# A change to a kernel

A Trainium2 kernel in Tile. Each change is traced through the code before it is run; then its result is given, and at the end why.

## The inputs

From the reference program:

~~~python
kernel_name = 'mk_adj_ffn_d1_adj_256_4eeb09'
def setup_inputs(seed: int = 0):
    np.random.seed(seed)
    _w = jnp.asarray
    def _rec_inputs():
        import jax
        import jax.numpy as jnp
        _gk = jax.random.key(seed)
        x = -0.001003 + 1 * jax.random.normal(jax.random.fold_in(_gk, 1), (3327, 256), jnp.float32)
        _w = (1.0 + jnp.arange(3327, dtype=jnp.float32)) ** -0.5
        _w = _w / _w.mean()
        _pij = jnp.clip(0.00240457 * _w[:, None] * _w[None, :], 0.0, 1.0)
        _a = jax.random.uniform(jax.random.fold_in(_gk, 2), (3327, 3327)) < _pij
        _a = jnp.logical_or(_a, jnp.eye(3327, dtype=bool))
        _af = _a.astype(jnp.float32)
        adj = _af
        return x, adj
    x, adj = _rec_inputs()
    def _L0_gnn_setup():
        import jax, jax.numpy as jnp
        import numpy as np
        N = 6144
        H = 4
        D = 64
        IN_F = 256
        OUT_F = 256
        ALPHA = 0.2
        LN_EPS = 1e-05
        ADJ_P = 0.005
        key = jax.random.key(seed)
        k1, k2, k3, k4 = jax.random.split(key, 4)
        x = jax.random.normal(k1, (N, IN_F), dtype=jnp.float32)
        u = jax.random.uniform(k2, (N, N))
        adj = (u < ADJ_P).astype(jnp.float32)
        adj = jnp.maximum(adj, jnp.eye(N, dtype=jnp.float32))
        lim_W = 1.414 * np.sqrt(6.0 / (IN_F + OUT_F))
        W = jax.random.uniform(k3, (IN_F, OUT_F), minval=-lim_W, maxval=lim_W, dtype=jnp.float32)
        lim_a = 1.414 * np.sqrt(6.0 / (2 * D + 1))
        a = jax.random.uniform(k4, (2 * D, 1), minval=-lim_a, maxval=lim_a, dtype=jnp.float32)
        gamma = jnp.ones((OUT_F,), dtype=jnp.float32)
        beta = jnp.zeros((OUT_F,), dtype=jnp.float32)
        return {'x': x, 'adj': adj, 'W': W, 'a': a, 'gamma': gamma, 'beta': beta}
    _L0_gnn_all = _L0_gnn_setup()
    _L0_gnn_in = {k: v for k, v in _L0_gnn_all.items() if k in ('W', 'a', 'gamma', 'beta', )}
    del _L0_gnn_all
    def _L0_ffn_setup():
        import jax, jax.numpy as jnp
        import numpy as np
        D_MODEL = 256
        N_EXPERTS = 16
        HIDDEN = 512
        SCALE = 0.02
        key = jax.random.key(seed)
        ks = jax.random.split(key, 5)
        x = jax.random.normal(ks[0], (4, 8192, D_MODEL), dtype=jnp.float32)
        gate_w = jax.random.normal(ks[1], (D_MODEL, N_EXPERTS), dtype=jnp.float32) * SCALE
        gate_b = jnp.zeros((N_EXPERTS,), dtype=jnp.float32)
        w1 = jax.random.normal(ks[2], (N_EXPERTS, D_MODEL, HIDDEN), dtype=jnp.float32) * SCALE
        w2 = jax.random.normal(ks[3], (N_EXPERTS, D_MODEL, HIDDEN), dtype=jnp.float32) * SCALE
        w3 = jax.random.normal(ks[4], (N_EXPERTS, HIDDEN, D_MODEL), dtype=jnp.float32) * SCALE
        return {'x': x, 'gate_w': gate_w, 'gate_b': gate_b, 'w1': w1, 'w2': w2, 'w3': w3}
    _L0_ffn_all = _L0_ffn_setup()
    _L0_ffn_in = {k: v for k, v in _L0_ffn_all.items() if k in ('gate_w', 'gate_b', 'w1', 'w2', 'w3', )}
    del _L0_ffn_all
    return {
        "x": x,
        "adj": adj,
        "L0_gnn_W": _L0_gnn_in["W"],
        "L0_gnn_a": _L0_gnn_in["a"],
        "L0_gnn_gamma": _L0_gnn_in["gamma"],
        "L0_gnn_beta": _L0_gnn_in["beta"],
        "L0_ffn_gate_w": _L0_ffn_in["gate_w"],
        "L0_ffn_gate_b": _L0_ffn_in["gate_b"],
        "L0_ffn_w1": _L0_ffn_in["w1"],
        "L0_ffn_w2": _L0_ffn_in["w2"],
        "L0_ffn_w3": _L0_ffn_in["w3"],
    }
~~~

## The kernel

This version passes the check below. Lines that stand in the diff are not repeated here, as marked.

~~~python
from contextlib import ExitStack
import concourse.bass as bass
import concourse.tile as tile
from concourse import mybir
from concourse._compat import with_exitstack
from concourse.masks import make_identity
F32 = mybir.dt.float32
FR = mybir.dt.float32r
BF = mybir.dt.bfloat16
AF = mybir.ActivationFunctionType
ALU = mybir.AluOpType
AX = mybir.AxisListType
P = 128
N = 3327
NT = 26
NP = NT * P
D = 256
H = 4
DH = 64
NE = 16
HID = 512
KC = D // P
JC = HID // P
GT = 4
GROUPS = [list(range(t, min(t + GT, NT))) for t in range(0, NT, GT)]
NG = len(GROUPS)
ALPHA = 0.2
EPS = 1e-5
# ... lines 29 to 36 stand in the diff
U32 = mybir.dt.uint32
@with_exitstack
# ... lines 39 to 60 stand in the diff
    gb_bc = row_broadcast(gate_b, NE, "gb_bc")
    gw_sb = const.tile([P, KC, NE], F32, name="gw_sb")
    nc.scalar.dma_start(gw_sb, gate_w.rearrange("(k p) e -> p k e", p=P))
    ident = const.tile([P, P], F32, name="ident")
    make_identity(nc, ident)
    ones = const.tile([P, P], BF, name="ones")
    nc.vector.memset(ones, 1.0)
    neg_half = const.tile([P, GT], F32, name="neg_half")
    nc.vector.memset(neg_half, -0.5)
    number = const.tile([P, NE], F32, name="number")
    nc.gpsimd.iota(number, pattern=[[1, NE]], base=0, channel_multiplier=0, allow_small_or_imprecise_dtypes=True)
    before = const.tile([P, P], BF, name="before")
    nc.gpsimd.affine_select(before, ones, pattern=[[1, P]], base=0, channel_multiplier=-1,
# ... lines 74 to 117 stand in the diff
                st = tiny.tile([P, 6], F32, name="st", bufs=4)
                nc.vector.bn_stats(st, src[t])
                nc.vector.bn_aggr(mv[:, t, :], st)
            rs = tiny.tile([P, 2, GT], F32, name=f"rs_{name}")
            nc.vector.tensor_scalar(rs[:, 0, :T], mv[:, :T, 1], EPS, None, op0=ALU.add)
            nc.gpsimd.tensor_tensor(rs[:, 0, :T], rs[:, 0, :T], neg_half[:, :T], op=ALU.pow)
            nc.vector.scalar_tensor_tensor(rs[:, 1, :T], mv[:, :T, 0], -1.0, rs[:, 0, :T], op0=ALU.mult, op1=ALU.mult)
            return rs
# ... lines 126 to 140 stand in the diff
        def h_stage(g):
            tiles = GROUPS[g]
            T = len(tiles)
            hi = hpool.tile([P, T, D + 2], FR, name=f"hi{g}")
# ... lines 145 to 153 stand in the diff
                for k in range(KC):
                    nc.scalar.activation(xnt[:, k, :], pt[:, k, :], AF.Identity, accum_out=total[:, k, n:n + 1])
                ph = ps_mm.tile([P, D + H], F32, name="ph")
                for k in range(KC):
                    nc.tensor.matmul(ph, xnt[:, k, :], w_sb[:, k, :], start=(k == 0), stop=(k == KC - 1))
                nc.scalar.copy(hi[:, t, :D], ph[:, :D])
                nc.vector.tensor_tensor(lo[:, t, :], ph[:, :D], hi[:, t, :D].bitcast(F32), op=ALU.subtract)
                nc.vector.tensor_copy(er[:, n, :], ph[:, D:])
            nc.gpsimd.tensor_tensor(X[g], X[g], beta_bc[:, None, :].to_broadcast([P, T, D]), op=ALU.add)
            HI.append(hi)
            LO.append(lo)
        on_off = hpool.tile([P, 2, NT, H], F32, name="on_off")
        csum = hpool.tile([P, D], F32, name="csum")
        def row_terms():
            nc.vector.scalar_tensor_tensor(er, er, ALPHA, er, op0=ALU.mult, op1=ALU.max)
            top = tiny.tile([P, NT, H], F32, name="top", bufs=1)
            nc.vector.tensor_scalar(top, er, NEG, None, op0=ALU.max)
            nc.vector.tensor_tensor(on_off[:, 0], er, top, op=ALU.subtract)
            nc.vector.tensor_scalar(on_off[:, 1], top, -1.0, NEG, op0=ALU.mult, op1=ALU.add)
            nc.vector.tensor_scalar(on_off, on_off, -150.0, None, op0=ALU.max)
            nc.scalar.activation(on_off, on_off, AF.Exp)
            sums = tiny.tile([P, KC], F32, name="sums", bufs=1)
            nc.vector.tensor_reduce(sums, total, AX.X, ALU.add)
            wide = work.tile([P, KC, P], F32, name="xnt")
            nc.vector.tensor_copy(wide, sums[:, :, None].to_broadcast([P, KC, P]))
            pc = ps_mm.tile([P, D + H], F32, name="ph")
            for k in range(KC):
                nc.tensor.matmul(pc[:, :D], wide[:, k, :], w_sb[:, k, :D], start=(k == 0), stop=(k == KC - 1))
            nc.scalar.copy(csum, pc[:, :D])
        def finish(g, agg):
            tiles = GROUPS[g]
            T = len(tiles)
            def heads(ap):
                return ap[:, :, None].to_broadcast([P, T, H])
            deg = heads(agg[:, :T, D])
            c = tiny.tile([P, 2, T, H], F32, name=f"c{T}")
            den = tiny.tile([P, 2, T, H], F32, name=f"den{T}")
            for i, kind in enumerate((float(N), 0.0)):
                nc.vector.scalar_tensor_tensor(c[:, i], deg, kind, on_off[:, i, tiles[0]:tiles[0] + T, :],
                                               op0=ALU.is_equal, op1=ALU.max)
            nc.vector.tensor_tensor(den[:, 0], c[:, 0], deg, op=ALU.mult)
            nc.vector.scalar_tensor_tensor(den[:, 1], deg, float(N), c[:, 1], op0=ALU.subtract, op1=ALU.mult)
            nc.vector.tensor_sub(den[:, 0], den[:, 0], den[:, 1])
# ... lines 197 to 203 stand in the diff
            yield
            wide = [P, T * H, DH]
            hv = hp[:, :T, :].rearrange("p t (h d) -> p (t h) d", h=H)
            av = agg[:, :T, :D]
            for t in range(T):
                at = agg[:, t, :D].rearrange("p (h d) -> p h d", h=H)
                nc.vector.tensor_tensor(at, at, c[:, 0, t, :, None].to_broadcast([P, H, DH]), op=ALU.mult)
            nc.vector.tensor_add(hp[:, :T, :], hp[:, :T, :], av)
            rs = moments([hp[:, t, :] for t in range(T)], T, "hp")
            yield
            for t in range(T):
                normalize(hp[:, t, :], hp[:, t, :], rs, t)
            nc.vector.tensor_tensor(hp[:, :T, :], hp[:, :T, :], gamma_bc[:, None, :].to_broadcast([P, T, D]), op=ALU.mult)
            nc.vector.tensor_add(X[g], X[g], hp[:, :T, :])
            r0 = tiles[0] * P
            nc.sync.dma_start(out[r0:r0 + T * P, :].rearrange("(t p) d -> p t d", p=P), X[g])
            yield
# ... lines 221 to 227 stand in the diff
            for t in range(T):
                pt = transposed(pay[:, t, :D])
                nc.scalar.copy(xt[:, t], pt)
            yield
            pl = ps_mm.tile([P, D + H], F32, name="ph")
            for t in range(T):
                for k in range(KC):
                    nc.tensor.matmul(pl[:, t * NE:(t + 1) * NE], xt[:, t, k, :], gw_sb[:, k, :],
                                     start=(k == 0), stop=(k == KC - 1))
            lg = tiny.tile([P, T, NE], F32, name=f"lg{T}")
            nc.vector.tensor_tensor(lg, pl[:, :T * NE].rearrange("p (t e) -> p t e", e=NE),
                                    gb_bc[:, None, :].to_broadcast([P, T, NE]), op=ALU.add)
            best = tiny.tile([P, T, 8], F32, name=f"best{T}")
            who = tiny.tile([P, T, 8], U32, name=f"who{T}")
            for t in range(T):
                nc.vector.max(best[:, t, :], lg[:, t, :])
                nc.vector.max_index(who[:, t, :], best[:, t, :], lg[:, t, :])
            names = pay[:, :T, D + 2:D + 4]
            nc.vector.tensor_copy(names, who[:, :, :2])
            hot = tiny.tile([P, T, 2, NE], F32, name=f"hot{T}")
            both = tiny.tile([P, T, NE], BF, name=f"both{T}")
            nc.vector.tensor_tensor(hot, number[:, None, None, :].to_broadcast([P, T, 2, NE]),
                                    names[:, :, :, None].to_broadcast([P, T, 2, NE]), op=ALU.is_equal)
            nc.vector.tensor_add(both, hot[:, :, 0, :], hot[:, :, 1, :])
            yield
            pl = ps_mm.tile([P, D + H], F32, name="ph")
            bv = both.rearrange("p t e -> p (t e)")
            nc.tensor.matmul(pl[:, :T * NE], before, bv, start=True, stop=False)
# ... lines 256 to 261 stand in the diff
            gap = tiny.tile([P, 2, T], F32, name=f"gap{T}")
            nc.vector.tensor_sub(gap[:, 0], best[:, :, 1], best[:, :, 0])
            nc.scalar.activation(gap[:, 0], gap[:, 0], AF.Exp)
            nc.vector.tensor_scalar(gap[:, 1], gap[:, 0], 1.0, None, op0=ALU.add)
            nc.vector.reciprocal(pay[:, :T, D], gap[:, 1])
            nc.vector.tensor_mul(pay[:, :T, D + 1], pay[:, :T, D], gap[:, 0])
            nc.sync.dma_start(normed[r0:r0 + T * P, :].rearrange("(t p) d -> p t d", p=P), pay[:, :T, :])
            at = tiny.tile([P, T, NE], F32, name=f"at{T}")
            to = tiny.tile([P, T, 2], F32, name=f"to{T}")
# ... lines 271 to 277 stand in the diff
            nc.vector.tensor_copy(toi, to)
            nc.vector.tensor_single_scalar(split[:, 0], toi, P - 1, op=ALU.bitwise_and)
# ... lines 280 to 286 stand in the diff
                nc.vector.tensor_scalar(hr[:, i, :], piece.rearrange("p e t -> p (e t)"), cr[:, 1, t, k:k + 1],
                                        code[:, tiles[t]:tiles[t] + 1], op0=ALU.is_equal, op1=ALU.mult)
# ... lines 289 to 296 stand in the diff
            g, mg = STEPS[step]
            T, c0, ms = len(GROUPS[g]), GROUPS[g][0] * P, GROUPS[mg]
            M = len(ms)
            sg = stage.tile([P, GT, GT * P], F32, name="sg")
            mk = masks.tile([P, GT, GT * P], FR, name="mk")
            nc.sync.dma_start(
                sg[:, :M, :T * P],
# ... lines 304 to 320 stand in the diff
            T, M = len(GROUPS[g]), len(GROUPS[mg])
            if g == 0 and mg + 1 < NG:
                if mg + 2 < NG:
                    load_x(mg + 2)
                h_stage(mg + 1)
# ... lines 326 to 449 stand in the diff
            for n in range(NT):
                for k in range(2):
                    i = nc.gpsimd.indirect_dma_start(
                        out=lists, out_offset=bass.IndirectOffsetOnAxis(ap=where[:, n, k:k + 1], axis=0),
                        in_=token[:, n:n + 1], in_offset=None)
# ... lines 455 to 472 stand in the diff
    import numpy as np
    import concourse.bacc as bacc
    from concourse.bass_utils import run_bass_kernel_spmd
    x = np.zeros((NP, D), np.float32)
    x[:N] = np.asarray(inputs["x"])
    adj_t = np.zeros((NP, NP), np.float32)
    adj_t[:N, :N] = np.asarray(inputs["adj"]).T
    host = {"x": x, "adj_t": adj_t}
    for name in _INS:
        host[name] = np.ascontiguousarray(inputs[_PRE + name])
    nc = bacc.Bacc("TRN2", target_bir_lowering=False, num_devices=1)
    arrays, args = {}, []
    for name, v in host.items():
        arrays[f"in_{name}"] = v
        args.append(nc.dram_tensor(f"in_{name}", v.shape, mybir.dt.from_np(v.dtype), kind="ExternalInput").ap())
    args.append(nc.dram_tensor("out_0", (NP, D), F32, kind="ExternalOutput").ap())
    with tile.TileContext(nc) as tc:
        gnn_moe(tc, *args)
    r = run_bass_kernel_spmd(nc, [arrays], core_ids=[0])
    return r.results[0]["out_0"][:N]
~~~

## The check

Each version is built for the chip and then run in the instruction-level simulator with its race detector on. The run must end, and the outputs must be finite and agree with the reference within bounds. A version can fail by a data race, a semaphore race, a deadlock, NaN or inf, wrong values, a read of memory that it has not written, or a refusal by the build. The simulator fills memory that was never written with NaN and refuses most reads of bytes that still belong to an earlier tile. Tile gives a tile its slot at its first write; tiles of one tag take their slots in the order in which the code first writes them, while other ready work may be reordered; a deadlock over slots is found when the kernel is built.

## Change 1, to the kernel above

~~~diff
--- before.py
+++ after.py
@@ -29,8 +29,13 @@
 NEG = -9000000000000000.0
 CAP = 512
 CT = CAP // P
-PIECES = -(-NP // CAP)
-LIST = PIECES * CAP
+EARLY = 2
+EARLY_GROUP = 4
+NL = NE + EARLY
+LIST = 4096
+NR = NE - EARLY
+ROOM = [384] * EARLY + [128] * EARLY + [512, 512, 480, 480, 448, 416, 416, 416, 416, 416, 416, 384, 384, 352]
+PIECES = -(-(NP - min(ROOM)) // CAP)
 ROW = D + 4
 NONE = float(1 << 20)
 I32 = mybir.dt.int32
@@ -39,22 +44,25 @@
 def gnn_moe(ctx: ExitStack, tc: tile.TileContext, x, adj_t, W, a, gamma, beta, gate_w, gate_b, w1, w2, w3, out):
     nc = tc.nc
     const = ctx.enter_context(tc.tile_pool(name="const", bufs=1))
-    wpool = ctx.enter_context(tc.tile_pool(name="wpool", bufs=2))
+    wpool = ctx.enter_context(tc.tile_pool(name="wpool", bufs=1))
     def row_broadcast(ap, size, name):
         t = const.tile([P, size], F32, name=name)
         nc.scalar.dma_start(t, bass.AP(tensor=ap.tensor, offset=ap.offset, ap=[[0, P], [1, size]]))
         return t
     X = []
-    def load_x(g):
+    def load_x(g, pieces=1):
         tiles = GROUPS[g]
-        xg = const.tile([P, len(tiles), D], F32, name=f"x{g}")
+        n = len(tiles)
+        xg = const.tile([P, n, D], F32, name=f"x{g}")
         r0 = tiles[0] * P
-        nc.sync.dma_start(xg, x[r0:r0 + len(tiles) * P, :].rearrange("(t p) d -> p t d", p=P))
+        rows = x[r0:r0 + n * P, :].rearrange("(t p) d -> p t d", p=P)
+        for i in range(0, n, n // pieces):
+            nc.sync.dma_start(xg[:, i:i + n // pieces, :], rows[:, i:i + n // pieces, :])
         X.append(xg)
-    load_x(0)
-    a_bc = row_broadcast(a, 2 * DH, "a_bc")
+    load_x(0, 4)
     w_sb = const.tile([P, KC, D + H], F32, name="w_sb")
     nc.scalar.dma_start(w_sb[:, :, :D], W.rearrange("(k p) d -> p k d", p=P))
+    a_bc = row_broadcast(a, 2 * DH, "a_bc")
     load_x(1)
     beta_bc = row_broadcast(beta, D, "beta_bc")
     gamma_bc = row_broadcast(gamma, D, "gamma_bc")
@@ -74,44 +82,75 @@
                             compare_op=ALU.is_gt, fill=0.0)
     token = const.tile([P, NT], I32, name="token")
     nc.gpsimd.iota(token, pattern=[[P, NT]], base=0, channel_multiplier=1)
-    base = const.tile([P, NE], F32, name="base")
-    nc.gpsimd.iota(base, pattern=[[LIST, NE]], base=0, channel_multiplier=0, allow_small_or_imprecise_dtypes=True)
+    base = const.tile([P, 2, NE], F32, name="base")
+    nc.gpsimd.iota(base, pattern=[[0, 2], [LIST, NE]], base=0, channel_multiplier=0,
+                   allow_small_or_imprecise_dtypes=True)
+    nc.gpsimd.iota(base[:, 1, :EARLY], pattern=[[LIST, EARLY]], base=NE * LIST, channel_multiplier=0,
+                   allow_small_or_imprecise_dtypes=True)
     column = const.tile([P, P], F32, name="column")
     nc.gpsimd.iota(column, pattern=[[1, P]], base=0, channel_multiplier=0, allow_small_or_imprecise_dtypes=True)
-    piece = const.tile([P, NE, CT], F32, name="piece")
-    nc.gpsimd.iota(piece, pattern=[[LIST // P, NE], [1, CT]], base=0, channel_multiplier=0,
+    piece = const.tile([P, NL, CT], F32, name="piece")
+    nc.gpsimd.iota(piece, pattern=[[LIST // P, NL], [1, CT]], base=0, channel_multiplier=0,
                    allow_small_or_imprecise_dtypes=True)
     code = const.tile([P, NT], F32, name="code")
     nc.gpsimd.iota(code, pattern=[[P, NT]], base=1, channel_multiplier=1, allow_small_or_imprecise_dtypes=True)
-    listed = const.tile([P, NE, CT], F32, name="listed")
+    listed = const.tile([P, NL, CT], F32, name="listed")
     nc.vector.memset(listed, 0.0)
-    index = const.tile([P, NE, CT], I32, name="index")
+    index = [const.tile([P, EARLY, CT], I32, name="index0"), const.tile([P, EARLY, CT], I32, name="index1"),
+             const.tile([P, NR, CT], I32, name="index2")]
+    count = const.tile([P, NL], F32, name="count")
+    expert = const.tile([P, NL], F32, name="expert")
+    nc.gpsimd.iota(expert[:, :2 * EARLY], pattern=[[0, 2], [1, EARLY]], base=0, channel_multiplier=0,
+                   allow_small_or_imprecise_dtypes=True)
+    behind = const.tile([P, NL], F32, name="behind")
+    for k in range(2):
+        nc.gpsimd.iota(behind[:, k * EARLY:(k + 1) * EARLY], pattern=[[LIST, EARLY]], base=k * NE * LIST,
+                       channel_multiplier=0, allow_small_or_imprecise_dtypes=True)
+    room = const.tile([P, NL], F32, name="room")
+    for i, n in enumerate(ROOM):
+        nc.gpsimd.memset(room[:, i:i + 1], float(n))
+    table = const.tile([P, 3, NL], I32, name="table")
     where = const.tile([P, NT, 2], I32, name="where")
     tot = const.tile([P, NE], BF, name="tot")
     nc.vector.memset(tot, 0.0)
-    chunks = const.tile([P, NE], I32, name="chunks")
     more = const.tile([P, 1], I32, name="more")
-    a_sum = const.tile([P, DH], F32, name="a_sum")
-    nc.vector.tensor_add(a_sum, a_bc[:, :DH], a_bc[:, DH:])
     normed = tc.dram_tile([NP, ROW], F32, name="normed")
     WE = {}
-    def load_expert(e):
-        t1 = wpool.tile([P, KC, HID], F32, name="w1e")
-        t2 = wpool.tile([P, KC, HID], F32, name="w2e")
-        t3 = wpool.tile([P, JC, D], F32, name="w3e")
-        nc.sync.dma_start(t1, w1[e].rearrange("(k p) h -> p k h", p=P))
-        nc.sync.dma_start(t2, w2[e].rearrange("(k p) h -> p k h", p=P))
-        nc.sync.dma_start(t3, w3[e].rearrange("(j p) o -> p j o", p=P))
-        WE[e] = (t1, t2, t3)
+    def load_expert(pool, e):
+        t1 = pool.tile([P, KC, HID], F32, name="w1e")
+        t2 = pool.tile([P, KC, HID], F32, name="w2e")
+        t3 = pool.tile([P, JC, D], F32, name="w3e")
+        at = bass.ds(e, 1)
+        nc.sync.dma_start(t1, w1[at].rearrange("o (k p) h -> p (o k) h", p=P))
+        nc.sync.dma_start(t2, w2[at].rearrange("o (k p) h -> p (o k) h", p=P))
+        nc.sync.dma_start(t3, w3[at].rearrange("o (j p) d -> p (o j) d", p=P))
+        return t1, t2, t3
+    work = ctx.enter_context(tc.tile_pool(name="work", bufs=2))
+    tiny = ctx.enter_context(tc.tile_pool(name="tiny", bufs=2))
+    small = ctx.enter_context(tc.tile_pool(name="small", bufs=4))
+    XE = [const.tile([P, CT, ROW], F32, name=f"xe{i}") for i in range(3)]
+    for xe in XE:
+        nc.gpsimd.memset(xe, 0.0)
+    ps_agg = ctx.enter_context(tc.tile_pool(name="ps_agg", bufs=4, space=bass.MemoryType.PSUM))
+    ps_tr = ctx.enter_context(tc.tile_pool(name="ps_tr", bufs=2, space=bass.MemoryType.PSUM))
+    ps_mm = ctx.enter_context(tc.tile_pool(name="ps_mm", bufs=2, space=bass.MemoryType.PSUM))
+    DUE = {4: [0, 4, 22, 36, 46, 84, 92, 112, 132], 2: [0, 3, 14, 24, 32, 50, 58, 72, 84]}
+    PRODUCT = 0.238
+    now = 0
+    pending = []
+    def proceed(products):
+        nonlocal now
+        while pending and pending[0][0] <= now:
+            next(pending.pop(0)[3], None)
+        now += products
+    def begin_finish(g, agg):
+        pieces = finish(g, agg)
+        pending.extend((now + due, g, i, pieces) for i, due in enumerate(DUE[len(GROUPS[g])]))
+        pending.sort(key=lambda p: p[:3])
     with ExitStack() as gnn:
         hpool = gnn.enter_context(tc.tile_pool(name="hpool", bufs=1))
         stage = gnn.enter_context(tc.tile_pool(name="stage", bufs=3))
         masks = gnn.enter_context(tc.tile_pool(name="masks", bufs=3))
-        work = gnn.enter_context(tc.tile_pool(name="work", bufs=2))
-        tiny = gnn.enter_context(tc.tile_pool(name="tiny", bufs=2))
-        ps_agg = gnn.enter_context(tc.tile_pool(name="ps_agg", bufs=4, space=bass.MemoryType.PSUM))
-        ps_tr = gnn.enter_context(tc.tile_pool(name="ps_tr", bufs=2, space=bass.MemoryType.PSUM))
-        ps_mm = gnn.enter_context(tc.tile_pool(name="ps_mm", bufs=2, space=bass.MemoryType.PSUM))
         def moments(src, T, name):
             mv = tiny.tile([P, GT, 2], F32, name=f"mv_{name}")
             for t in range(T):
@@ -126,15 +165,18 @@
         def normalize(dst, src, rs, t):
             nc.scalar.activation(dst, src, AF.Identity, bias=rs[:, 1, t:t + 1], scale=rs[:, 0, t:t + 1])
         def transposed(src):
-            pt = ps_tr.tile([P, KC, P], F32, name="pt")
+            pt = ps_tr.tile([P, CAP], F32, name="pt")[:, :KC * P].rearrange("p (k q) -> p k q", k=KC)
             for k in range(KC):
                 nc.tensor.transpose(pt[:, k, :], src[:, k * P:(k + 1) * P], ident)
             return pt
-        for k in range(KC):
-            ha = work.tile([P, H, DH], F32, name="ha", bufs=1)
-            nc.vector.tensor_tensor(ha, w_sb[:, k, :D].rearrange("p (h d) -> p h d", h=H),
-                                    a_sum[:, None, :].to_broadcast([P, H, DH]), op=ALU.mult)
-            nc.vector.tensor_reduce(w_sb[:, k, D:], ha, AX.X, ALU.add)
+        def score_columns():
+            a_sum = tiny.tile([P, DH], F32, name="a_sum", bufs=1)
+            nc.vector.tensor_add(a_sum, a_bc[:, :DH], a_bc[:, DH:])
+            for k in range(KC):
+                ha = work.tile([P, H, DH], F32, name="ha", bufs=1)
+                nc.vector.tensor_tensor(ha, w_sb[:, k, :D].rearrange("p (h d) -> p h d", h=H),
+                                        a_sum[:, None, :].to_broadcast([P, H, DH]), op=ALU.mult)
+                nc.vector.tensor_reduce(w_sb[:, k, D:], ha, AX.X, ALU.add)
         HI, LO = [], []
         er = hpool.tile([P, NT, H], F32, name="er")
         total = hpool.tile([P, KC, NT], F32, name="total")
@@ -145,9 +187,12 @@
             lo = hpool.tile([P, T, D], FR, name=f"lo{g}")
             nc.gpsimd.memset(hi[:, :, D:].bitcast(F32), 1.0)
             rs = moments([X[g][:, t, :] for t in range(T)], T, "x")
+            if g == 0:
+                score_columns()
+            xns = work.tile([P, GT, ROW], F32, name="pay")
             for t in range(T):
                 n = tiles[t]
-                xn = work.tile([P, D], F32, name="xn")
+                xn = xns[:, t, :D]
                 normalize(xn, X[g][:, t, :], rs, t)
                 pt = transposed(xn)
                 xnt = work.tile([P, KC, P], F32, name="xnt")
@@ -197,7 +242,7 @@
             nc.vector.reciprocal(den[:, 1], den[:, 0])
             nc.vector.tensor_sub(c[:, 0], c[:, 0], c[:, 1])
             nc.vector.tensor_mul(c, c, den[:, 1:2].to_broadcast([P, 2, T, H]))
-            hp = work.tile([P, GT, D], F32, name="hp")
+            hp = work.tile([P, GT, D], F32, name="hp", bufs=1)
             for t in range(T):
                 for h in range(H):
                     nc.scalar.mul(hp[:, t, h * DH:(h + 1) * DH], csum[:, h * DH:(h + 1) * DH], c[:, 1, t, h:h + 1])
@@ -221,7 +266,7 @@
             rs = moments([X[g][:, t, :] for t in range(T)], T, "x1")
             yield
             pay = work.tile([P, GT, ROW], F32, name="pay")
-            xt = work.tile([P, GT, KC, P], F32, name="xt", bufs=1)
+            xt = work.tile([P, GT, KC, P], F32, name="xt")
             for t in range(T):
                 normalize(pay[:, t, :D], X[g][:, t, :], rs, t)
             yield
@@ -256,6 +301,7 @@
             for s in range(1, T):
                 nc.tensor.matmul(pl[:, s * NE:T * NE], ones, bv[:, :(T - s) * NE], start=False, stop=False)
             nc.tensor.matmul(pl[:, :T * NE], ones, tot[:, None, :].to_broadcast([P, T, NE]), start=False, stop=True)
+            late = int(g > EARLY_GROUP)
             more_tot = tiny.tile([P, NE], F32, name="more_tot")
             nc.vector.tensor_reduce(more_tot, both.rearrange("p t e -> p e t"), AX.X, ALU.add)
             nc.vector.tensor_add(tot, tot, more_tot)
@@ -271,7 +317,7 @@
             split = tiny.tile([P, 2, T, 2], I32, name=f"split{T}")
             cr = tiny.tile([P, 2, T, 2], F32, name=f"cr{T}")
             nc.vector.tensor_tensor(at, pl[:, :T * NE].rearrange("p (t e) -> p t e", e=NE),
-                                    base[:, None, :].to_broadcast([P, T, NE]), op=ALU.add)
+                                    base[:, late:late + 1, :].to_broadcast([P, T, NE]), op=ALU.add)
             nc.vector.tensor_tensor(hot, hot, at[:, :, None, :].to_broadcast([P, T, 2, NE]), op=ALU.mult)
             nc.vector.tensor_reduce(to, hot, AX.X, ALU.add)
             toi = where[:, tiles[0]:tiles[0] + T, :]
@@ -280,7 +326,7 @@
             nc.vector.tensor_single_scalar(split[:, 1], toi, 7, op=ALU.logical_shift_right)
             nc.vector.tensor_copy(cr, split)
             hc = work.tile([P, 2 * GT, P], FR, name="hc", bufs=1)
-            hr = work.tile([P, 2 * GT, NE * CT], FR, name="hr", bufs=1)
+            hr = work.tile([P, 2 * GT, NL * CT], FR, name="hr", bufs=1)
             for i in range(2 * T):
                 t, k = divmod(i, 2)
                 nc.vector.tensor_scalar(hc[:, i, :], column, cr[:, 0, t, k:k + 1], None, op0=ALU.is_equal)
@@ -289,8 +335,108 @@
             yield
             pl = ps_mm.tile([P, D + H], F32, name="ph")
             for i in range(2 * T):
-                nc.tensor.matmul(pl[:, :NE * CT], hc[:, i, :], hr[:, i, :], start=(i == 0), stop=(i == 2 * T - 1))
-            nc.vector.tensor_add(listed, listed, pl[:, :NE * CT].rearrange("p (e t) -> p e t", t=CT))
+                nc.tensor.matmul(pl[:, :NL * CT], hc[:, i, :], hr[:, i, :], start=(i == 0), stop=(i == 2 * T - 1))
+            nc.vector.tensor_add(listed, listed, pl[:, :NL * CT].rearrange("p (e t) -> p e t", t=CT))
+            if g == EARLY_GROUP:
+                early_lists()
+            if g == NG - 1:
+                all_lists()
+        def numbers(dst, lists, name):
+            empty = tiny.tile(list(lists.shape), F32, name=name, bufs=1)
+            nc.vector.tensor_scalar(empty, lists, 0.0, NONE, op0=ALU.is_equal, op1=ALU.mult)
+            nc.vector.scalar_tensor_tensor(dst, lists, -1.0, empty, op0=ALU.add, op1=ALU.add)
+        def tokens_so_far():
+            pl = ps_mm.tile([P, D + H], F32, name="ph")
+            nc.tensor.matmul(pl[:, :NE], ones, tot, start=True, stop=True)
+            return pl
+        def early_lists():
+            numbers(index[0], listed[:, :EARLY, :], "empty0")
+            pl = tokens_so_far()
+            nc.vector.tensor_copy(count[:, :EARLY], pl[:, :EARLY])
+            nc.vector.memset(tot[:, :EARLY], 0.0)
+            for i in range(EARLY):
+                fetch(i)
+        def all_lists():
+            numbers(index[1], listed[:, NE:, :], "empty1")
+            for i in range(EARLY, 2 * EARLY):
+                fetch(i)
+            pl = tokens_so_far()
+            nc.vector.tensor_copy(count[:, EARLY:2 * EARLY], pl[:, :EARLY])
+            key = tiny.tile([P, NR], F32, name="key", bufs=1)
+            rank = tiny.tile([P, NR], F32, name="rank", bufs=1)
+            hotr = tiny.tile([P, NR, NR], F32, name="hotr", bufs=1)
+            by = tiny.tile([P, NR, NR], F32, name="by", bufs=1)
+            def across(ap):
+                return ap[:, None, :].to_broadcast([P, NR, NR])
+            def along(ap):
+                return ap[:, :, None].to_broadcast([P, NR, NR])
+            nc.vector.scalar_tensor_tensor(key, pl[:, EARLY:NE], float(NE), number[:, EARLY:], op0=ALU.mult,
+                                           op1=ALU.subtract)
+            nc.vector.tensor_tensor(by, across(key), along(key), op=ALU.is_gt)
+            nc.vector.tensor_reduce(rank, by, AX.X, ALU.add)
+            nc.vector.tensor_tensor(hotr, across(rank), along(number[:, :NR]), op=ALU.is_equal)
+            nc.vector.tensor_tensor(by, hotr, across(number[:, EARLY:]), op=ALU.mult)
+            nc.vector.tensor_reduce(expert[:, 2 * EARLY:], by, AX.X, ALU.add)
+            nc.vector.tensor_copy(table[:, 0], expert)
+            order = work.tile([P, GT, D], F32, name="hp", bufs=1).rearrange("p t d -> p (t d)")[:, :NR * CT * NR].rearrange(
+                "p (r t e) -> p r t e", r=NR, t=CT)
+            numbered = tiny.tile([P, NR, CT], F32, name="numbered", bufs=1)
+            ranked = tiny.tile([P, NR, CT], F32, name="ranked", bufs=1)
+            numbers(numbered, listed[:, EARLY:NE, :], "empty2")
+            for r in range(NR):
+                nc.vector.tensor_tensor(order[:, r], numbered.rearrange("p e t -> p t e"),
+                                        hotr[:, r:r + 1, :].to_broadcast([P, CT, NR]), op=ALU.mult)
+            nc.vector.tensor_reduce(ranked, order, AX.X, ALU.add)
+            nc.vector.tensor_copy(index[2], ranked)
+            nc.vector.tensor_tensor(by, hotr, across(pl[:, EARLY:NE]), op=ALU.mult)
+            nc.vector.tensor_reduce(count[:, 2 * EARLY:], by, AX.X, ALU.add)
+            left = tiny.tile([P, NL], F32, name="left", bufs=1)
+            full = tiny.tile([P, NL, PIECES], F32, name="full", bufs=1)
+            edge = tiny.tile([P, PIECES], F32, name="edge", bufs=1)
+            chunks = tiny.tile([P, NL], F32, name="chunks", bufs=1)
+            mxc = tiny.tile([P, 1], F32, name="mxc", bufs=1)
+            nc.gpsimd.iota(edge, pattern=[[CAP, PIECES]], base=0, channel_multiplier=0,
+                           allow_small_or_imprecise_dtypes=True)
+            nc.vector.tensor_scalar(behind[:, 2 * EARLY:], expert[:, 2 * EARLY:], float(LIST), None, op0=ALU.mult)
+            nc.vector.tensor_add(behind, behind, room)
+            nc.vector.tensor_copy(table[:, 1], behind)
+            nc.vector.tensor_sub(left, count, room)
+            nc.vector.tensor_tensor(full, left[:, :, None].to_broadcast([P, NL, PIECES]),
+                                    edge[:, None, :].to_broadcast([P, NL, PIECES]), op=ALU.is_gt)
+            nc.vector.tensor_reduce(chunks, full, AX.X, ALU.add)
+            nc.vector.tensor_copy(table[:, 2], chunks)
+            nc.vector.tensor_reduce(mxc, chunks, AX.X, ALU.max)
+            nc.vector.tensor_copy(more, mxc)
+        READY = {}
+        def index_of(i):
+            k = 2 if i >= 2 * EARLY else i // EARLY
+            return index[k][:, i - EARLY * k, :]
+        def at_rows(idx, t, m=P):
+            return bass.IndirectOffsetOnAxis(ap=idx[:m, t:t + 1], axis=0)
+        def gather(xe, idx, tiles, name, limit=NP):
+            for t in range(tiles):
+                nc.gpsimd.indirect_dma_start(out=xe[:, t, :], out_offset=None, in_=normed[:limit], in_offset=at_rows(idx, t),
+                                             bounds_check=limit - 1, oob_is_err=False)
+            hit = small.tile([P, CT, 2], F32, name="hit")
+            weight = small.tile([P, CT], F32, name="weight")
+            nc.vector.scalar_tensor_tensor(hit[:, :tiles], xe[:, :tiles, D + 2:], name, xe[:, :tiles, D:D + 2],
+                                           op0=ALU.is_equal, op1=ALU.mult)
+            nc.vector.tensor_reduce(weight[:, :tiles], hit[:, :tiles], AX.X, ALU.add)
+            return xe, idx, weight
+        def row_tiles(n):
+            return [(t, min(P, n - t * P)) for t in range(-(-n // P))]
+        def fetch(i):
+            READY[i] = gather(XE[i % 3], index_of(i), len(row_tiles(ROOM[i])), expert[:, i:i + 1],
+                              NP if i >= EARLY else (GROUPS[EARLY_GROUP][-1] + 1) * P)
+        def turned(xe, n):
+            xt = work.tile([P, GT, KC, P], F32, name="xt").rearrange("p (a b) k q -> p a (b k q)", a=KC)
+            tiles = len(row_tiles(n))
+            for k in range(KC):
+                pt = ps_tr.tile([P, CAP], F32, name="pt")
+                for t in range(tiles):
+                    nc.tensor.transpose(pt[:, t * P:(t + 1) * P], xe[:, t, k * P:(k + 1) * P], ident)
+                nc.scalar.copy(xt[:, k, :tiles * P], pt[:, :tiles * P])
+            return xt
         STEPS = [(g, mg) for g in range(NG) for mg in range(NG)]
         MK = {}
         def mask(step):
@@ -304,17 +450,6 @@
                 adj_t[ms[0] * P:(ms[0] + M) * P, c0:c0 + T * P].rearrange("(m p) c -> p m c", p=P))
             nc.vector.tensor_scalar(mk[:, :M, :T * P], sg[:, :M, :T * P], 0.0, None, op0=ALU.is_gt)
             MK[step] = mk
-        DUE = [0, 6, 28, 46, 58, 100, 112, 138, 168]
-        now = 0
-        pending = []
-        def proceed(until):
-            while pending and pending[0][0] <= until:
-                _, g, i, pieces = pending.pop(0)
-                next(pieces, None)
-        def begin_finish(g, agg):
-            pieces = finish(g, agg)
-            pending.extend((now + due, g, i, pieces) for i, due in enumerate(DUE))
-            pending.sort(key=lambda p: p[:3])
         h_stage(0)
         mask(0)
         for step, (g, mg) in enumerate(STEPS):
@@ -326,124 +461,89 @@
             if step + 1 < len(STEPS):
                 mask(step + 1)
             if mg == 0:
-                pa = [ps_agg.tile([P, D + 2], F32, name="pa") for _ in range(T)]
-                agg = work.tile([P, GT, D + 1], F32, name="agg")
+                pa = [ps_agg.tile([P, CAP], F32, name="pa")[:, :D + 2] for _ in range(T)]
+                agg = work.tile([P, GT, D + 1], F32, name="agg", bufs=1)
             mk = MK.pop(step)
             order = [(m, t) for t in range(T) for m in range(M)] if mg in (0, NG - 1) else \
                 [(m, t) for m in range(M) for t in range(T)]
+            if step == len(STEPS) - 1:
+                xt = turned(READY[0][0], ROOM[0])
             for m, t in order:
-                proceed(now)
+                proceed(1)
                 first, last = mg == 0 and m == 0, mg == NG - 1 and m == M - 1
                 lhs = mk[:, m, t * P:(t + 1) * P]
                 nc.tensor.matmul(pa[t], lhs, HI[mg][:, m, :], start=first, stop=False)
                 nc.tensor.matmul(pa[t][:, :D], lhs, LO[mg][:, m, :], start=False, stop=last)
-                now += 1
                 if last:
                     nc.scalar.copy(agg[:, t, :], pa[t][:, :D + 1])
             if mg == NG - 1:
                 if g == 0:
                     row_terms()
                 begin_finish(g, agg)
-                if g in (2, 3):
-                    load_expert(g - 2)
-        proceed(now + max(DUE))
-        empty = tiny.tile([P, NE, CT], F32, name="empty", bufs=1)
-        nc.vector.tensor_scalar(empty, listed, 0.0, NONE, op0=ALU.is_equal, op1=ALU.mult)
-        nc.vector.scalar_tensor_tensor(index, listed, -1.0, empty, op0=ALU.add, op1=ALU.add)
-        pl = ps_mm.tile([P, D + H], F32, name="ph")
-        nc.tensor.matmul(pl[:, :NE], ones, tot, start=True, stop=True)
-        count = tiny.tile([P, NE], F32, name="count", bufs=1)
-        nc.vector.tensor_copy(count, pl[:, :NE])
-        full = tiny.tile([P, NE, PIECES], F32, name="full", bufs=1)
-        edge = tiny.tile([P, PIECES], F32, name="edge", bufs=1)
-        nch = tiny.tile([P, NE], F32, name="nch", bufs=1)
-        mxc = tiny.tile([P, 1], F32, name="mxc", bufs=1)
-        nc.gpsimd.iota(edge, pattern=[[CAP, PIECES]], base=0, channel_multiplier=0,
-                       allow_small_or_imprecise_dtypes=True)
-        nc.vector.tensor_tensor(full, count[:, :, None].to_broadcast([P, NE, PIECES]),
-                                edge[:, None, :].to_broadcast([P, NE, PIECES]), op=ALU.is_gt)
-        nc.vector.tensor_reduce(nch, full, AX.X, ALU.add)
-        nc.vector.tensor_scalar(nch, nch, 1.0, None, op0=ALU.max)
-        nc.vector.tensor_copy(chunks, nch)
-        nc.vector.tensor_reduce(mxc, nch, AX.X, ALU.max)
-        nc.vector.tensor_copy(more, mxc)
+                if g == 2:
+                    WE[0] = load_expert(wpool, 0)
     with ExitStack() as ffn:
-        keep = ffn.enter_context(tc.tile_pool(name="keep", bufs=1))
-        XE = [keep.tile([P, CT, ROW], F32, name=f"xe{i}") for i in range(3)]
-        for xe in XE:
-            nc.gpsimd.memset(xe, 0.0)
-        inp = ffn.enter_context(tc.tile_pool(name="inp", bufs=2))
-        small = ffn.enter_context(tc.tile_pool(name="small", bufs=3))
+        wmore = ffn.enter_context(tc.tile_pool(name="wmore", bufs=3))
         hidden = ffn.enter_context(tc.tile_pool(name="hidden", bufs=2))
         gates = ffn.enter_context(tc.tile_pool(name="gates", bufs=3))
-        ps_h = ffn.enter_context(tc.tile_pool(name="ps_h", bufs=2, space=bass.MemoryType.PSUM))
-        ps_y = ffn.enter_context(tc.tile_pool(name="ps_y", bufs=2, space=bass.MemoryType.PSUM))
-        ps_t = ffn.enter_context(tc.tile_pool(name="ps_t", bufs=2, space=bass.MemoryType.PSUM))
-        def at_rows(idx, t):
-            return bass.IndirectOffsetOnAxis(ap=idx[:, t:t + 1], axis=0)
-        def fetch(xe, idx, name):
-            for t in range(CT):
-                nc.gpsimd.indirect_dma_start(out=xe[:, t, :], out_offset=None, in_=normed, in_offset=at_rows(idx, t),
-                                             bounds_check=NP - 1, oob_is_err=False)
-            hit = small.tile([P, CT, 2], F32, name="hit")
-            weight = small.tile([P, CT], F32, name="weight")
-            nc.vector.scalar_tensor_tensor(hit, xe[:, :, D + 2:], name, xe[:, :, D:D + 2],
-                                           op0=ALU.is_equal, op1=ALU.mult)
-            nc.vector.tensor_reduce(weight, hit, AX.X, ALU.add)
-            return xe, idx, weight
-        def turned(xe):
-            xt = inp.tile([P, KC, CAP], F32, name="xte")
-            for k in range(KC):
-                pt = ps_t.tile([P, CAP], F32, name="pt")
-                for t in range(CT):
-                    nc.tensor.transpose(pt[:, t * P:(t + 1) * P], xe[:, t, k * P:(k + 1) * P], ident)
-                nc.scalar.copy(xt[:, k, :], pt)
-            return xt
-        def up(w, xt):
+        def up(w, xt, n):
             t1, t2, _ = w
             hid = hidden.tile([P, JC, CAP], F32, name="hid")
             for j in range(JC):
-                p1 = ps_h.tile([P, CAP], F32, name="p1")
-                p2 = ps_h.tile([P, CAP], F32, name="p2")
+                p1 = ps_agg.tile([P, CAP], F32, name="pa")
+                p2 = ps_agg.tile([P, CAP], F32, name="pa")
                 for p, wt in ((p1, t1), (p2, t2)):
                     for k in range(KC):
-                        nc.tensor.matmul(p, wt[:, k, j * P:(j + 1) * P], xt[:, k, :],
+                        nc.tensor.matmul(p[:, :n], wt[:, k, j * P:(j + 1) * P], xt[:, k, :n],
                                          start=(k == 0), stop=(k == KC - 1))
                 s = gates.tile([P, CAP], F32, name="s")
-                nc.scalar.activation(s, p1, AF.Silu)
-                nc.vector.tensor_mul(hid[:, j, :], s, p2)
+                nc.scalar.activation(s[:, :n], p1[:, :n], AF.Silu)
+                nc.vector.tensor_mul(hid[:, j, :n], s[:, :n], p2[:, :n])
+                proceed(8 * 0.43 * n / CAP / PRODUCT)
             return hid
-        def down(w, hid, idx, weight):
+        def down(w, hid, n, idx, weight):
             done = []
-            for t in range(CT):
-                py = ps_y.tile([P, D], F32, name="py")
+            for t, m in row_tiles(n):
+                py = ps_mm.tile([P, D + H], F32, name="ph")
                 for j in range(JC):
-                    nc.tensor.matmul(py, hid[:, j, t * P:(t + 1) * P], w[2][:, j, :],
+                    nc.tensor.matmul(py[:m, :D], hid[:, j, t * P:t * P + m], w[2][:, j, :],
                                      start=(j == 0), stop=(j == JC - 1))
                 y = gates.tile([P, D], F32, name="y", bufs=6)
-                nc.vector.tensor_scalar(y, py, weight[:, t:t + 1], None, op0=ALU.mult)
-                i = nc.gpsimd.indirect_dma_start(out=out, out_offset=at_rows(idx, t), in_=y, in_offset=None,
+                nc.vector.tensor_scalar(y[:m], py[:m, :D], weight[:m, t:t + 1], None, op0=ALU.mult)
+                i = nc.gpsimd.indirect_dma_start(out=out, out_offset=at_rows(idx, t, m), in_=y[:m], in_offset=None,
                                                  bounds_check=NP - 1, oob_is_err=False, compute_op=ALU.add)
                 for earlier in done:
                     tc.declare_no_dep(i.ins, earlier.ins, reason="rows of different tokens")
                 done.append(i)
-        def begin(e):
-            return fetch(XE[e % 3], index[:, e, :], float(e))
-        ready = {e: begin(e) for e in range(2)}
-        xt = turned(ready[0][0])
-        for e in range(NE):
-            hid = up(WE[e], xt)
-            if 0 < e < NE - 1:
-                load_expert(e + 1)
-            if e + 2 < NE:
-                ready[e + 2] = begin(e + 2)
-            if e + 1 < NE:
-                xt = turned(ready[e + 1][0])
-            down(WE[e], hid, *ready.pop(e)[1:])
-        many = nc.values_load(more[0:1, 0:1], min_val=1, max_val=PIECES)
-        with tc.If(many > 1):
-            lists = tc.dram_tile([NE * LIST, 1], I32, name="lists")
-            blank = keep.tile([P, NE * LIST // P], I32, name="blank")
+                proceed(1.74 / PRODUCT)
+        def load_ranked(i):
+            e = nc.sync.value_load(table[0:1, 0, i:i + 1], min_val=EARLY, max_val=NE - 1)
+            WE[i] = load_expert(wmore, e)
+        WE[1] = load_expert(wmore, 1)
+        for i in range(NL):
+            n = ROOM[i]
+            if i == EARLY:
+                while pending:
+                    proceed(1)
+                for ahead in range(2 * EARLY, 2 * EARLY + 2):
+                    load_ranked(ahead)
+            if i > 0 and i + 1 >= 2 * EARLY and i + 1 < NL and i + 1 not in READY:
+                fetch(i + 1)
+            if i == EARLY:
+                xt = turned(READY[i][0], n)
+            w = WE[i % EARLY] if i < 2 * EARLY else WE.pop(i)
+            hid = up(w, xt, n)
+            if i + 2 >= 2 * EARLY and i + 2 < NL:
+                fetch(i + 2)
+            if i + 1 < NL and i + 1 != EARLY:
+                xt = turned(READY[i + 1][0], ROOM[i + 1])
+            down(w, hid, n, *READY.pop(i)[1:])
+            if i >= 2 * EARLY and i + 2 < NL:
+                load_ranked(i + 2)
+        many = nc.values_load(more[0:1, 0:1], min_val=0, max_val=PIECES)
+        with tc.If(many > 0):
+            lists = tc.dram_tile([NL * LIST, 1], I32, name="lists")
+            blank = hidden.tile([P, NL * LIST // P], I32, name="blank", bufs=1)
             nc.gpsimd.memset(blank, 1 << 20)
             nc.sync.dma_start(lists.rearrange("(p q) c -> p (q c)", p=P), blank)
             scattered = []
@@ -455,18 +555,16 @@
                     for earlier in scattered:
                         tc.declare_no_dep(i.ins, earlier.ins, reason="different places")
                     scattered.append(i)
-            with tc.For_i(0, NE) as e:
-                w = (wpool.tile([P, KC, HID], F32, name="w1e"), wpool.tile([P, KC, HID], F32, name="w2e"),
-                     wpool.tile([P, JC, D], F32, name="w3e"))
-                nc.sync.dma_start(w[0], w1[bass.ds(e, 1)].rearrange("o (k p) h -> p (o k) h", p=P))
-                nc.sync.dma_start(w[1], w2[bass.ds(e, 1)].rearrange("o (k p) h -> p (o k) h", p=P))
-                nc.sync.dma_start(w[2], w3[bass.ds(e, 1)].rearrange("o (j p) d -> p (o j) d", p=P))
-                n = nc.values_load(chunks[0:1, bass.ds(e, 1)], min_val=1, max_val=PIECES)
-                with tc.For_i(1, n) as i:
+            with tc.For_i(0, NL) as i:
+                e = nc.values_load(table[0:1, 0, bass.ds(i, 1)], min_val=0, max_val=NE - 1)
+                begin = nc.values_load(table[0:1, 1, bass.ds(i, 1)], min_val=0, max_val=(NL - 1) * LIST + CAP)
+                n = nc.values_load(table[0:1, 2, bass.ds(i, 1)], min_val=0, max_val=PIECES)
+                w = load_expert(wpool, e)
+                with tc.For_i(0, n) as c:
                     idx = small.tile([P, CT], I32, name="idx")
-                    nc.sync.dma_start(idx, lists[bass.ds(e * LIST + i * CAP, CAP)].rearrange("(t p) c -> p (t c)", p=P))
-                    xe, idx, weight = fetch(XE[0], idx, number[:, bass.ds(e, 1)])
-                    down(w, up(w, turned(xe)), idx, weight)
+                    nc.sync.dma_start(idx, lists[bass.ds(begin + c * CAP, CAP)].rearrange("(t p) c -> p (t c)", p=P))
+                    xe, _, weight = gather(XE[0], idx, CT, expert[:, bass.ds(i, 1)])
+                    down(w, up(w, turned(xe, CAP), CAP), CAP, idx, weight)
 _PRE = "L0_"
 _INS = ["gnn_W", "gnn_a", "gnn_gamma", "gnn_beta", "ffn_gate_w", "ffn_gate_b", "ffn_w1", "ffn_w2", "ffn_w3"]
 def kernel(**inputs):
~~~

### Trace

1. Hunks in order.
   - Constants: NL=18, LIST=4096, NR=14, 18 `ROOM` entries, PIECES=ceil((3328-128)/512)=7.
   - `wpool` goes to bufs=1. `load_x` is split into pieces and `a_bc` moves.
   - `base` becomes [P,2,16]; `piece` and `listed` widen to 18. New: `index` list, `count`, `expert`, `behind`, `room`, `table`.
   - `load_expert` takes a pool and a dynamic slice.
   - `work`, `tiny`, `small`, `XE` and three PSUM pools move to the outer stack. `proceed` and `begin_finish` move out too.
   - `hpool`, `stage` and `masks` stay in the `gnn` stack.
   - `pt` and `pa` become full banks. `xn` comes from tag `pay`. `hp` and `agg` get bufs=1, `xt` bufs=2.
   - `late` selects the base row; `hr` widens to 72 columns; `early_lists` and `all_lists` run at the end of a finish.
   - The closing `proceed(now + max(DUE))` inside `gnn` is removed.
   - The expert loop uses ranked experts, variable `n` and `proceed` calls. The overflow loop reads `table`.

2. PSUM: `ps_agg` 4 + `ps_tr` 2 + `ps_mm` 2 = 8 banks. Each `pa` and `pt` is 512×4 = 2048 bytes, one bank. `ph` uses at most 260 columns, and NL*CT=72 fits. No new PSUM pool opens in `ffn`. This closes.

3. SBUF in the gnn phase, bytes per partition, padded to 32.
   - const: X 26624, XE 3×4160=12480, the rest about 8608, total 47712.
   - wpool 12288.
   - work: pay 8320, xnt 2048, ha 1024, hp 4096, xt 8192, agg 4112, hc 4096, hr 2304, total 34192.
   - tiny: about 10208, of which `hotr` and `by` are 800 each. small: 384.
   - hpool: 26848+26624+416+224+832+1024 = 55968. stage and masks: 49152.
   - Sum 209904 against about 208 KiB. It fits with about 3 KiB spare. In ffn, wmore 36864, hidden 18688 and gates 12288 replace 105120.

4. List arithmetic. Does a list position run into the next list? `to` = e*4096+rank, and rank is below 3328. After group 4 the first two experts use base (16+e)*4096, and `tot[:, :EARLY]` is zeroed by `early_lists`. Shift by 7 gives e*32+chunk, which `piece` matches with LIST//P=32. The largest value is under 73728, exact in fp32. Overflow reads end at room+7*512 ≤ 512+3584=4096. This closes.

5. Ranking. `key`=16*count-number has no ties, so `rank` is a permutation of 0..13. `hotr[r,e]` is rank[e]==r. `order` needs 14*4*14=784 of the 1024 elements in tag `hp`. `ranked` sums one nonzero term of at most 2^20. Each instruction has at most one PSUM tensor input. `expert[:, :4]` is 0,1,0,1 from the iota and the rest is reduced before `table[:, 0]` is copied. This closes.

6. Schedule of the early fetch. A full group has 26×4=104 products. Group 4 begins finishing at now=520 and its last piece is due at 652. The last step starts at 672, so `READY[0]` exists when `turned(READY[0][0], ROOM[0])` is traced. `normed[:limit]` stops at row 2560, and groups 0 to 4 have stored those rows by then. The unwritten rows of groups 5 and 6 are outside the gather.

7. XE and weights. Fetches 0 and 1 take XE[0] and XE[1]; `all_lists` fetches 2 and 3 into XE[2] and XE[0]. Expert 0 has been transposed before that. `wmore` holds WE[1], 4 and 5 in three slots, and 6 comes after WE[1] is finished at i=3. `XE` is memset whole, so a dropped gather row leaves finite data, and its scatter is dropped by the same index. No fault there.

8. The removed drain. What is pending when `gnn` closes? Group 6 is T=2, 52 products, from 624 to 676. Group 5's pieces at 624+0, 4, 22, 36 and 46 have run by then; those due at 708, 716, 736 and 756 have not. For group 6, `begin_finish(g, agg)` is called after the last product loop, with now=676 and the first due at 676+0. `begin_finish` only extends `pending`; a generator body does not start until `next`. After it come only `if g == 2` and the end of the `with ExitStack() as gnn` block. No `proceed` stands in between, so all nine pieces of group 6 are still untraced.

9. What does group 6's piece 0 touch? Up to the first `yield` it has `on_off[:, i, tiles[0]:tiles[0] + T, :]` as an input for `c`, then the `hp` tile, then `nc.scalar.mul(hp[...], csum[...], c[...])`. The destinations `c`, `den` and `hp` are in outer pools. `agg` is in `work`, also outer. But `on_off = hpool.tile(...)` and `csum = hpool.tile(...)` are unchanged, and `hpool` was entered in `gnn`. Could `er` or `HI` matter as well? They are read only by the loop and `row_terms`, both done.

10. First `next` of that piece. The ffn block opens `wmore`, `hidden` and `gates`, then writes `WE[1] = load_expert(wmore, 1)`. `up(w, xt, n)` at i=0, j=0 writes `s` and `hid[:, 0, :n]` in the new pools. Only then does `proceed(8 * 0.43 * n / CAP / PRODUCT)` find due 676 ≤ 676 and trace piece 0. So `on_off` and `csum` are read after their pool has closed and after later tiles are written in program order.

11. Do the bytes overlap? The ffn pools take 67840 bytes from where the gnn pools began, and `hpool` was first there with 55968. If space is handed out from that point, all of `hpool` lies under `wmore`, `hidden` and `gates`. `on_off` (832) and `csum` (1024) are declared early, likely under the first `wmore` weights. Could a release that waits for late accessors rescue it? A release is generated from a tile's accessors, but whether one traced after the pool exit counts is not printed. The Trainium skill does not say. The code itself puts the new owner's writes before the read.

12. Other late pieces: group 5's remaining ones and group 6's later ones use X, `work`, `tiny`, `pay`, `listed`, `normed` and PSUM tags, all outer. Group 6's rows of `out` are disjoint from rows added by experts 0 and 1, whose early lists hold only tokens below 2560. These close.

13. Weighing: space, list arithmetic, ranking and buffer rotation hold. The one access without a closing line is group 6's first finish piece reading `on_off` and `csum` out of the closed `hpool`. It occurs on every schedule. The expected form is a read of bytes that belong to another tile, met at the start of the expert phase; a refusal at build is the next possibility, and a release that is deferred past the late reads would let it pass.

Verdict before the run: it reads memory that it has not written, or goes out of bounds (chance of passing: 27 in 100).

### Result

The version passed the check. It also gave the right result on a Trainium2 chip.

## Why change 1 passed

A near version deadlocked:

~~~text
DeadlockException: Deadlock detected!
Tile sg_3235 (needed by I-3237, InstDMACopy from kernel.py::448) is waiting for a slot of tag 'sg' (without tag= or offset=, a tile's tag is its name) of pool 'stage' (bufs=3); all of that tag's slots are held by sg_3195, sg_3197, sg_3199.
Tile pa_3359 (needed by I-3361, InstMatmult from kernel.py::497) is waiting for a slot of tag 'pa' (without tag= or offset=, a tile's tag is its name) of pool 'ps_agg' (bufs=4); all of that tag's slots are held by pa_3006, pa_3007, pa_3331, pa_3332.
[cut]
~~~

From that version to this one (the hunks that bear on the fault; 5 others are left out):

~~~diff
--- before.py
+++ after.py
@@ -128,5 +129,7 @@
     tiny = ctx.enter_context(tc.tile_pool(name="tiny", bufs=2))
     small = ctx.enter_context(tc.tile_pool(name="small", bufs=4))
-    stage = ctx.enter_context(tc.tile_pool(name="stage", bufs=3))
+    XE = [const.tile([P, CT, ROW], F32, name=f"xe{i}") for i in range(3)]
+    for xe in XE:
+        nc.gpsimd.memset(xe, 0.0)
     ps_agg = ctx.enter_context(tc.tile_pool(name="ps_agg", bufs=4, space=bass.MemoryType.PSUM))
     ps_tr = ctx.enter_context(tc.tile_pool(name="ps_tr", bufs=2, space=bass.MemoryType.PSUM))
@@ -147,4 +150,5 @@
     with ExitStack() as gnn:
         hpool = gnn.enter_context(tc.tile_pool(name="hpool", bufs=1))
+        stage = gnn.enter_context(tc.tile_pool(name="stage", bufs=3))
         masks = gnn.enter_context(tc.tile_pool(name="masks", bufs=3))
         def moments(src, T, name):
@@ -404,5 +408,5 @@
             nc.vector.tensor_reduce(mxc, chunks, AX.X, ALU.max)
             nc.vector.tensor_copy(more, mxc)
-        XE, READY = [], {}
+        READY = {}
         def index_of(i):
             k = 2 if i >= 2 * EARLY else i // EARLY
@@ -423,10 +427,6 @@
             return [(t, min(P, n - t * P)) for t in range(-(-n // P))]
         def fetch(i):
-            if not XE:
-                for _ in range(3):
-                    xe = stage.tile([P, CT, GT * P], F32, name="sg")[:, :, :ROW]
-                    nc.gpsimd.memset(xe, 0.0)
-                    XE.append(xe)
-            READY[i] = gather(XE[i % 3], index_of(i), len(row_tiles(ROOM[i])), expert[:, i:i + 1])
+            READY[i] = gather(XE[i % 3], index_of(i), len(row_tiles(ROOM[i])), expert[:, i:i + 1],
+                              NP if i >= EARLY else (GROUPS[EARLY_GROUP][-1] + 1) * P)
         def turned(xe, n):
             xt = work.tile([P, GT, KC, P], F32, name="xt").rearrange("p (a b) k q -> p a (b k q)", a=KC)
~~~

The easiest place to break was the gather buffers of the experts. The first two are filled while the mask loop still runs: group 4's last finish piece, due at 520 + 132 = 652, calls `early_lists()`, and the products run to 676. `mask(step + 1)` therefore still needs `sg` tiles afterwards.

In the near version `fetch` took three tiles named `sg` from `stage` (bufs=3) and kept them in `XE` for every expert. In its message `sg_3235` waits while `sg_3195`, `sg_3197`, `sg_3199` hold all slots. These three numbers lie two apart, as one tile and one memset per turn of the loop in `fetch` give: they are the three `XE` tiles. `sg_3235`, needed by the DMA copy I-3237, fits the order `sg`, `mk`, `dma_start` in `mask`: it is a later mask load. The `pa_3359` line is likely a consequence, since the mask products cannot advance; the report is cut there.

The passing version writes `XE = [const.tile([P, CT, ROW], F32, name=f"xe{i}") for i in range(3)]`. Three separate names hold three buffers, and `sg` in the `gnn` stack serves masks alone. The deciding rule, stated in the message, is that a tag has `bufs` slots and a held slot is not given out.

Group 6's late reads of `on_off` and `csum`, after their pool closed, also survived. The likely reason is that Tile schedules after the whole kernel is traced and a tile's release depends on all its accessors, late ones included. No message shows this directly.

The trace in hindsight. Steps 9 to 11 found a true order: group 6's first piece is traced after `WE[1] = load_expert(wmore, 1)` and reads `on_off` and `csum` from `hpool`. The wrong step is 11. It posed the release question, left it open, and still counted trace order as the order of ownership. A release that depends on all accessors makes the new owner wait for the late reads. In the printed code that wait closes no cycle: the piece needs `agg`, `c`, `den` and `hp` from outer pools and none of the expert tiles. Step 13's "The expected form is a read of bytes that belong to another tile" then fell.

Step 3 counted the three `XE` buffers in `const`, and step 7 followed their contents and reuse. Neither step said that this placement keeps them off the slots of `sg`, which is what the near version got wrong.

Step 3 is slightly off: `agg` is 4112 bytes and pads to 4128, giving 209920 in total and about 2,900 spare. The conclusion stands. The products and due times in steps 6 and 8 recount correctly.

To carry over. When long-lived buffers are first written inside a loop, check that they do not occupy the slots of a tag that the rest of the loop still needs. For a tile read after its pool closes under Tile, test whether the new owner's wait for that read forms a cycle before calling it stale.
